# A change to a kernel

A Trainium2 kernel in Tile. Each change is traced through the code before it is run; then its result is given, and at the end why.

## The inputs

From the reference program:

~~~python
kernel_name = 'mk_decoder_preln_d2_seqx_r4_2c236e'
~~~

The reference program's inputs, by name, type and shape:

~~~text
x: float32 [2, 1024, 256]
ctx_768: float32 [2, 64, 192]
mask_BxS2_bk0: bool [2, 64]
L0_attn_ln1_g: float32 [256]
L0_attn_ln1_b: float32 [256]
L0_attn_wq: float32 [256, 256]
L0_attn_wk: float32 [256, 256]
L0_attn_wv: float32 [256, 256]
L0_attn_wo: float32 [256, 256]
L0_attn_bo: float32 [256]
L0_attn_ln2_g: float32 [256]
L0_attn_ln2_b: float32 [256]
L0_attn_w_ff1: float32 [256, 1024]
L0_attn_b_ff1: float32 [1024]
L0_attn_w_ff2: float32 [1024, 256]
L0_attn_b_ff2: float32 [256]
L0_attn_w_d: float32 [256, 256]
L0_attn_b_d: float32 [256]
L0_xattn_ln_x_g: float32 [192]
L0_xattn_ln_x_b: float32 [192]
L0_xattn_ln_l_g: float32 [256]
L0_xattn_ln_l_b: float32 [256]
L0_xattn_qn_g: float32 [64]
L0_xattn_kn_g: float32 [64]
L0_xattn_Wq: float32 [256, 256]
L0_xattn_Wkv: float32 [512, 192]
L0_xattn_Wlkv: float32 [512, 256]
L0_xattn_Wo: float32 [256, 256]
L0_xattn_bo: float32 [256]
L0_ffn_wf: float32 [256, 256]
L0_ffn_uf: float32 [256, 256]
L0_ffn_bf: float32 [256]
L0_ffn_wi: float32 [256, 256]
L0_ffn_ui: float32 [256, 256]
L0_ffn_bi: float32 [256]
L0_ffn_wc: float32 [256, 256]
L0_ffn_uc: float32 [256, 256]
L0_ffn_bc: float32 [256]
L0_ffn_wo: float32 [256, 256]
L0_ffn_uo: float32 [256, 256]
L0_ffn_bo: float32 [256]
L0_ffn_in_c: float32 [256]
L1_attn_Wqkv: float32 [16, 256, 48]
L1_attn_bqkv: float32 [16, 48]
L1_attn_Wout: float32 [256, 256]
L1_attn_bout: float32 [256]
L1_xattn_wq: float32 [256, 256]
L1_xattn_bq: float32 [256]
L1_xattn_wk: float32 [192, 256]
L1_xattn_bk: float32 [256]
L1_xattn_wv: float32 [192, 256]
L1_xattn_bv: float32 [256]
L1_xattn_wo: float32 [256, 256]
L1_xattn_bo: float32 [256]
L1_ffn_router_w: float32 [256, 8]
L1_ffn_w0_kernel: float32 [8, 256, 1368]
L1_ffn_w1_kernel: float32 [8, 256, 1368]
L1_ffn_wo_kernel: float32 [8, 1368, 256]
~~~

## The kernel

This version passes the check below. Parts that the changes do not touch are left out, as marked.

~~~python
from contextlib import ExitStack, contextmanager
from itertools import chain, zip_longest
import concourse.bass as bass
import concourse.tile as tile
from concourse import mybir
from concourse.masks import make_identity
from concourse._compat import with_exitstack
F32 = mybir.dt.float32
BF16 = mybir.dt.bfloat16
U8 = mybir.dt.uint8
AF = mybir.ActivationFunctionType
ALU = mybir.AluOpType
AX = mybir.AxisListType
P = 128
B, N, D = 2, 1024, 256
NT = B * N // P
TB = N // P
DC = D // P
CTX, CK, CP = 64, 192, 96
FF = 1024
EPS = 1e-5
NEG = -1e30
G, E, C, SG = 8, 8, 64, 256
# ... lines 24 to 37 left out
    plan, at = {}, 0
# ... lines 39 to 52 left out
        for name, (at, ch, cols) in plan.items()
    }
def drain(steps):
    for _ in steps:
        pass
class Core:
# ... lines 59 to 70 left out
    def t(self):
        return self.ps.tile([P, 512], F32, tag="t", bufs=self.count["t"], name="ps_t")
    def o(self):
        return self.ps.tile([P, 512], F32, tag="o", bufs=self.count["o"], name="ps_o")
    def small(self, shape, tag, bufs=4):
        return self.tiny.tile(shape, F32, tag=tag, bufs=bufs, name=tag)
    def evac(self, out, in_):
# ... lines 78 to 80 left out
        else:
            self.nc.scalar.copy(out, in_)
    def vec(self, name, i=0, parts=P):
        at = VEC[name][0] + i
        return self.vecs[:parts, at : at + 1]
    def affine(self, out, in_, scale, bias, kc):
        if kc % 2 == 0:
            self.nc.vector.tensor_scalar(out, in_, scale, bias, ALU.mult, ALU.add)
        else:
            self.nc.scalar.activation(out, in_, AF.Identity, bias=bias, scale=scale)
    def rsqrt(self, v, n, parts=P):
        nc = self.nc
        if n <= 8:
            y = self.small([P, n], f"rs_y{n}")
            nc.gpsimd.tensor_tensor(y[:parts], v, self.minus_half[:parts, :n], ALU.pow)
            return y
        sd = self.small([P, n], f"rs_sd{n}")
        y = self.small([P, n], f"rs_y{n}")
        t = self.small([P, n], f"rs_t{n}")
        nc.scalar.activation(sd[:parts], v, AF.Sqrt)
        nc.vector.reciprocal(y[:parts], sd[:parts])
        nc.vector.tensor_mul(t[:parts], y[:parts], y[:parts])
        nc.vector.tensor_mul(t[:parts], t[:parts], v)
        nc.vector.tensor_scalar(t[:parts], t[:parts], -0.5, 1.5, ALU.mult, ALU.add)
        nc.vector.tensor_mul(y[:parts], y[:parts], t[:parts])
        return y
    def ln_stats(self, rows, n, twice=False, parts=P):
        nc = self.nc
        st = self.small([P, n, 6], f"ln_st{n}")
        mv = self.small([P, n, 2], f"ln_mv{n}")
        for i in range(n):
            nc.vector.bn_stats(st[:parts, i, :], rows(i))
        for i in range(n):
            nc.vector.bn_aggr(mv[:parts, i, :], st[:parts, i, :])
        ve = self.small([P, n], f"ln_ve{n}")
        nc.vector.tensor_scalar_add(ve[:parts], mv[:parts, :, 1], EPS)
        r = self.rsqrt(ve[:parts], n, parts)
        if not twice:
            return mv, r
        u = self.small([P, n], f"ln_u{n}")
        nc.vector.tensor_mul(u[:parts], r[:parts], r[:parts])
        nc.vector.tensor_mul(u[:parts], u[:parts], mv[:parts, :, 1])
        nc.vector.tensor_scalar_add(u[:parts], u[:parts], EPS)
        r2 = self.rsqrt(u[:parts], n, parts)
        rr = self.small([P, n], f"ln_rr{n}")
        nc.vector.tensor_mul(rr[:parts], r2[:parts], r[:parts])
        return mv, r, rr
    def ln_apply(self, out, in_, mv, r, i):
        self.nc.vector.tensor_scalar(
            out, in_, mv[:, i, 0:1], r[:, i : i + 1], ALU.subtract, ALU.mult
        )
    def feature_major(self, rows, dst, put=None):
        for kc in range(DC):
            tb = self.t()
            for i in range(4):
                self.nc.tensor.transpose(tb[:, i * P : (i + 1) * P], rows(i)[:, kc * P : (kc + 1) * P], self.ident)
            if put is None:
                self.evac(dst[:, kc, :], tb)
            else:
                put(dst[:, kc, :], tb, kc)
# ... lines 141 to 143 left out
    def add_row(self, four, name):
        self.nc.gpsimd.tensor_tensor(four, four, self.row(name).unsqueeze(1).to_broadcast([P, 4, D]), ALU.add)
# ... lines 146 to 150 left out
def norm_rows(k, pool, x, g, twice=False, bufs=2):
    rows = lambda i: x[:, 4 * g + i, :]
    got = k.ln_stats(rows, 4, twice)
    r = got[-1]
    xh = pool.tile([P, 4, D], F32, tag="xh", bufs=bufs, name="xh")
    for i in range(4):
        k.ln_apply(xh[:, i, :], rows(i), got[0], r, i)
    return xh
class Linear:
# ... lines 160 to 169 left out
    def turned(self, rows, out, put):
        k = self.k
        for kc in range(DC):
            tb = k.t()
            for i in range(4):
                k.nc.tensor.transpose(tb[:, i * P : (i + 1) * P], rows[:, i, kc * P : (kc + 1) * P], k.ident)
            put(out[:, kc, :], tb, kc)
    def norm(self, b, half):
# ... lines 178 to 182 left out
        mv, r, rr = k.ln_stats(rows, 4, twice=True)
        xh = self.rows4("xh").rearrange("p (t d) -> p t d", d=D)
        for i in range(4):
            k.ln_apply(xh[:, i, :], rows(i), mv, rr, i)
        self.turned(
            xh, self.hT[b][:, :, half * 512 : (half + 1) * 512],
            lambda out, in_, kc: k.affine(out, in_, k.vec("ln1_g", kc), k.vec("ln1_b", kc), kc),
        )
        for i in range(4):
            k.ln_apply(self.h0[:, 4 * g + i, :], rows(i), mv, r, i)
    def keys(self, b):
        k, nc, w = self.k, self.k.nc, self.w
        scale = 64.0 ** -0.25
        hT = self.hT[b]
        kT = self.kT[b] = self.long("kT")
        for mc in range(DC):
# ... lines 199 to 208 left out
            m = k.small([P, 1], "k_m")
            nc.vector.tensor_reduce(m, s, AX.X, ALU.max, negate=True)
            nc.vector.tensor_scalar_mul(m, m, scale)
            nc.scalar.activation(
                kT[:, mc, :], s, AF.Exp, bias=m, scale=scale, accum_out=self.ksum[:, b, mc : mc + 1]
            )
        nc.vector.reciprocal(self.ksum[:, b, :], self.ksum[:, b, :])
# ... lines 216 to 229 left out
    def values(self, b):
        vr = self.vr[b] = self.own.tile([P, TB, D], F32, tag="vr", bufs=2, name="vr")
        for g in range(2):
            s = self.rows_of(b, g, "wv")
            self.k.nc.scalar.copy(vr[:, 4 * g : 4 * g + 4, :].rearrange("p t d -> p (t d)"), s)
    def queries(self, b):
        k, nc = self.k, self.k.nc
        scale = 64.0 ** -0.25
        qT = self.qT[b] = self.long("qT")
        for g in range(2):
# ... lines 240 to 242 left out
            m, sm = k.small([P, 16], "q_m"), k.small([P, 16], "q_s")
            nc.vector.tensor_reduce(m, s, AX.X, ALU.max)
            nc.vector.tensor_tensor(q3, s, m.unsqueeze(2).to_broadcast([P, 16, 64]), ALU.subtract)
            nc.scalar.activation(qe, qe, AF.Exp, scale=scale)
            nc.vector.tensor_reduce(sm, q3, AX.X, ALU.add)
            nc.vector.reciprocal(sm, sm)
            nc.vector.tensor_tensor(q3, q3, sm.unsqueeze(2).to_broadcast([P, 16, 64]), ALU.mult)
# ... lines 250 to 253 left out
    def context(self, b):
# ... lines 255 to 257 left out
        for at in range(0, TB, 4):
# ... lines 259 to 269 left out
        for pr in range(DC):
            for i in range(TB):
                nc.tensor.matmul(
                    t[:, pr * P : (pr + 1) * P],
                    lhsT=vr[:, i, pr * P : (pr + 1) * P],
                    rhs=krs[i // 4][:, i % 4, pr * P : (pr + 1) * P],
                    start=(i == 0),
                    stop=(i == TB - 1),
                )
        for hh in range(2):
            sl = slice(hh * 64, hh * 64 + 64)
            nc.vector.tensor_copy(c[sl, :, sl], t[sl, : DC * P].rearrange("p (r d) -> p r d", r=DC)[:, :, sl])
        t = k.t()
        for pr in range(DC):
            nc.tensor.matmul(
                t[:, pr * D : (pr + 1) * D], lhsT=c[:, pr, :], rhs=w["wo"][:, pr, :], start=True, stop=True
            )
        wc = self.wc[b] = self.own.tile([P, DC, D], F32, tag=f"wc{b}", bufs=1, name=f"wc{b}")
        sums = self.ksum[:, b, :]
        nc.vector.scalar_tensor_tensor(
            wc[:64, 0, :], t[:64, :D], sums[:64, 0:1], k.row("bo")[:64], ALU.mult, ALU.add
        )
        nc.vector.tensor_scalar_mul(wc[64:, 0, :], t[64:, :D], sums[64:, 0:1])
        nc.vector.tensor_scalar_mul(wc[:, 1, :], t[:, D:], sums[:, 1:2])
    def attend(self, b):
        k, nc = self.k, self.k.nc
        for g in range(2):
            s = k.s()
            for i in range(4):
                at = (4 * g + i) * P
                for pr in range(DC):
                    nc.tensor.matmul(
                        s[:, i * D : (i + 1) * D],
                        lhsT=self.qT[b][:, pr, at : at + P],
                        rhs=self.wc[b][:, pr, :],
                        start=(pr == 0),
                        stop=(pr == DC - 1),
# ... lines 307 to 309 left out
    def front(self, g):
# ... lines 311 to 313 left out
        mv, r = k.ln_stats(rows, 4)
        xh = self.four("xh").rearrange("p (t d) -> p t d", d=D)
        for i in range(4):
            k.ln_apply(xh[:, i, :], rows(i), mv, r, i)
        hT = self.ffT[g] = self.four("hT2").rearrange("p (c n) -> p c n", c=DC)
        self.turned(
            xh, hT, lambda out, in_, kc: k.affine(out, in_, k.vec("ln2_g", kc), k.vec("ln2_b", kc), kc)
        )
    def back(self, g):
# ... lines 323 to 336 left out
        for f2 in range(4):
            fT = self.pool.tile([P, 2, 512], F32, tag="fT", bufs=4, name="fT")
            for i in range(2):
                tb = k.t()
                fc = 2 * f2 + i
                for kc in range(DC):
                    nc.tensor.matmul(
                        tb,
# ... lines 345 to 349 left out
                nc.scalar.activation(fT[:, i, :], tb, AF.Gelu_apprx_tanh, bias=k.vec("b_ff1", fc))
# ... lines 351 to 364 left out
        oT = self.four("oT").rearrange("p (c n) -> p c n", c=DC)
        for dc in range(DC):
            nc.scalar.activation(
                oT[:, dc, :], out[:, dc * 512 : (dc + 1) * 512], AF.Identity, bias=k.vec("b_ff2", dc)
# ... lines 369 to 371 left out
        nc.vector.tensor_tensor(four, four, k.row("b_d").unsqueeze(1).to_broadcast([P, 4, D]), ALU.add)
        s = k.f()
        for i in range(4):
            for c in range(DC):
                nc.tensor.matmul(
                    s[:, i * D : (i + 1) * D],
                    lhsT=oT[:, c, i * P : (i + 1) * P],
# ... lines 379 to 384 left out
    def attention(self, own):
# ... lines 386 to 407 left out
        drain(self.back(0))
        self.attend(1)
    def rest(self):
        drain(self.back(1))
        for g in range(2, 4):
            self.front(g)
class Latent:
# ... lines 415 to 417 left out
    def __init__(self, k, x, wt, pool):
# ... lines 419 to 422 left out
        self.pair1 = tile("pair1", [P, P])
        self.pair1h = tile("pair1h", [P, P], BF16)
        self.ones_h = tile("ones_h", [P, P], BF16)
        self.ident_h = tile("ident_h", [P, P], BF16)
        nc.gpsimd.memset(self.pair1, 0.0)
        for hh in range(2):
            sl = slice(hh * 64, hh * 64 + 64)
            nc.gpsimd.memset(self.pair1[sl, sl], 1.0)
        nc.gpsimd.tensor_copy(self.pair1h, self.pair1)
        nc.gpsimd.memset(self.ones_h, 1.0)
        nc.gpsimd.tensor_copy(self.ident_h, k.ident)
        self.parts = []
        for i in range(2):
# ... lines 436 to 446 stand in the diff
        cr = tile("cr", [P, CK])
        nc.sync.dma_start(out=cr, in_=ctx)
        m8 = tile("m8", [P, B * CTX], U8)
        nc.sync.dma_start(out=m8, in_=mask[0].partition_broadcast(P))
        self.mrow = tile("mrow", [P, B, CTX])
        nc.vector.tensor_copy(self.mrow.rearrange("p b n -> p (b n)"), m8)
        nc.vector.tensor_scalar(self.mrow, self.mrow, 1.0, -NEG, ALU.subtract, ALU.mult)
        c8 = tile("c8", [P, B], U8)
        for hh in range(2):
            for b in range(B):
                nc.sync.dma_start(
                    out=c8[hh * 64 : hh * 64 + 64, b : b + 1],
# ... lines 459 to 462 left out
        nc.vector.tensor_scalar(self.mcol, self.mcol, 1.0, -NEG, ALU.subtract, ALU.mult)
# ... lines 464 to 467 left out
        mv, r = k.ln_stats(lambda i: cr, 1)
        nc.vector.tensor_scalar(cr, cr, mv[:, 0, 0:1], r[:, 0:1], ALU.subtract, ALU.mult)
        yield
        tb = k.t()
        for kc in range(2):
            nc.tensor.transpose(tb[:CP, kc * P : (kc + 1) * P], cr[:, kc * CP : (kc + 1) * CP], k.ident)
        xcT = tile("xcT", [CP, 2, B, 2, CTX])
        for kc in range(2):
            for d in range(2):
                k.affine(
                    xcT[:, kc, :, d, :],
                    tb[:CP, kc * P : (kc + 1) * P].rearrange("p (b n) -> p b n", b=B),
# ... lines 480 to 482 left out
        for b in range(B):
            tb = k.t()
            for kc in range(2):
                nc.tensor.matmul(
                    tb,
# ... lines 488 to 493 left out
            sq = pool.tile([P, D], F32, tag="cksq", bufs=2, name="cksq")
            nc.scalar.copy(kt, tb[:, :D])
            for hh in range(2):
                sl = slice(hh * 64, hh * 64 + 64)
                nc.vector.tensor_copy(
                    self.vbd[sl, b, :, hh, :],
                    tb[sl, D:].rearrange("p (r h d) -> p r h d", h=2, d=64)[:, :, hh, :],
                )
            yield
            nc.vector.tensor_mul(sq, kt, kt)
            ss = k.small([P, 4], "ss4")
            nc.vector.tensor_reduce(ss, sq.rearrange("p (h d) -> p h d", d=64), AX.X, ALU.add)
            nc.vector.tensor_scalar(ss, ss, 1.0 / 64, 1e-16, ALU.mult, ALU.max)
            ri = k.rsqrt(ss, 4)
            k3 = kt.rearrange("p (h d) -> p h d", d=64)
            nc.vector.tensor_tensor(k3, k3, ri.unsqueeze(2).to_broadcast([P, 4, 64]), ALU.mult)
            tb = k.t()
            for pr in range(2):
                nc.tensor.transpose(tb[:, pr * P : (pr + 1) * P], kt[:, pr * P : (pr + 1) * P], k.ident)
            for hh in range(2):
                sl = slice(hh * 64, hh * 64 + 64)
                nc.vector.tensor_scalar_mul(
                    self.kbd[sl, b, :, hh, :],
                    tb[sl, : 2 * P].rearrange("p (r d n) -> p r d n", r=2, d=2)[:, :, hh, :],
                    self.gk[sl],
                )
            yield
# ... lines 521 to 528 stand in the diff
                for i in range(4):
                    at = (kc * 4 + i) * P
                    nc.tensor.transpose(s[:, at : at + P], xh[:, i, kc * P : (kc + 1) * P], k.ident)
            for kc in range(DC):
                k.affine(
# ... lines 534 to 542 stand in the diff
                for kc in range(DC):
                    nc.tensor.matmul(
                        s[:, i * 512 : (i + 1) * 512],
                        lhsT=lnT[:, kc, (t + i) * P : (t + i + 1) * P],
                        rhs=w["qk"][:, kc, :],
                        start=(kc == 0),
                        stop=(kc == DC - 1),
                    )
# ... lines 551 to 558 stand in the diff
        vr = self.vr[b] = keep.tile([P, TB, D], F32, tag="vr", bufs=1, name="vr")
        for t in range(0, TB, 4):
            s = k.s()
            for i in range(4):
                for kc in range(DC):
                    nc.tensor.matmul(
                        s[:, i * D : (i + 1) * D],
                        lhsT=lnT[:, kc, (t + i) * P : (t + i + 1) * P],
                        rhs=w["v"][:, kc, :],
                        start=(kc == 0),
                        stop=(kc == DC - 1),
# ... lines 570 to 577 stand in the diff
                q3, q3, ri[:, t * 8 : (t + 4) * 8].unsqueeze(2).to_broadcast([P, 32, 64]), ALU.mult
            )
            yield
        for pr in range(2):
            u = 2 * b + pr
            for tiles, name, at, g in ((self.q, "qT", 0, self.gq), (self.kt, "kT", D, self.gk)):
                dst = tiles[u] = keep.tile([P, N], F32, tag=name, bufs=2, name=name)
                s = k.s()
                for t in range(TB):
                    nc.tensor.transpose(
                        s[:, t * P : (t + 1) * P], qk[:, t, at + pr * P : at + (pr + 1) * P], k.ident
                    )
                nc.scalar.activation(dst, s, AF.Copy, scale=g)
                if pr:
# ... lines 592 to 594 left out
    def maxima(self, u):
        k, nc, pool = self.k, self.k.nc, self.late
        b, pr = divmod(u, 2)
        q, kt = self.q[u], self.kt[u]
        part = pool.tile([P, 3, TB, 2], F32, tag="part", bufs=2, name="part")
        for j in range(2):
            s = k.s()
            for i in range(4):
                nc.tensor.matmul(
                    s[:, i * P : (i + 1) * P],
                    lhsT=q[:, (4 * j + i) * P : (4 * j + i + 1) * P],
                    rhs=self.kbd[:, b, pr].rearrange("p h n -> p (h n)"),
                    start=(i == 0),
                    stop=(i == 3),
                    skip_group_check=True,
                )
            s3 = s[:, :512].rearrange("p (g n) -> p g n", n=CTX)
            nc.vector.tensor_tensor(
                s3, s3, self.mrow[:, b].unsqueeze(1).to_broadcast([P, 8, CTX]), ALU.add
            )
            nc.vector.tensor_reduce(
                part[:, 2, 4 * j : 4 * j + 4, :].rearrange("p t h -> p (t h)"), s3, AX.X, ALU.max, negate=True
            )
            yield
        for qt in range(TB):
            for half in range(2):
                s = k.s()
                s3 = s.rearrange("p (h n) -> p h n", h=2)
                for hh in range(2):
                    rows = slice(hh * 64, hh * 64 + 64)
# ... lines 625 to 631 left out
                nc.vector.tensor_reduce(part[:, half, qt, :], s3, AX.X, ALU.max, negate=True)
                yield
        m = pool.tile([P, TB, 2], F32, tag="m", bufs=2, name="m")
        nc.vector.tensor_tensor(m, part[:, 0], part[:, 1], ALU.min)
        nc.vector.tensor_tensor(m, m, part[:, 2], ALU.min)
# ... lines 637 to 641 left out
    def augment(self, u):
        k, nc, pool = self.k, self.k.nc, self.late
        tb = k.t().bitcast(BF16)
        mp = self.parts[u % 2].rearrange("p t h c -> p t (h c)")
        for t in range(TB):
            nc.tensor.transpose(tb[:, t * P : (t + 1) * P], mp[:, t, :], self.ident_h)
        rows = self.rows[u] = pool.tile([P, N], BF16, tag="mrows", bufs=2, name="mrows")
        nc.vector.tensor_copy(rows, tb)
    def product(self):
        k, nc, pool = self.k, self.k.nc, self.late
        u, j, kk, first, last, pT, acc = self.waiting.pop(0)
        b, pr = divmod(u, 2)
        if first:
            self.o = k.o()
        if kk < TB:
            for hh in range(2):
                h = 2 * pr + hh
                nc.tensor.matmul(
                    self.o[hh * 64 : hh * 64 + 64, :],
                    lhsT=self.vr[b][:, kk, h * 64 : (h + 1) * 64],
                    rhs=pT[:, hh, :],
                    start=first,
                    stop=last,
                    skip_group_check=True,
                )
        else:
            nc.tensor.matmul(
                self.o, lhsT=self.vbd[:, b, pr].rearrange("p h d -> p (h d)"), rhs=pT[:, 0, :],
                start=first, stop=last, skip_group_check=True,
            )
            self.text_pT = pT
# ... lines 673 to 689 stand in the diff
        q, kt, rows = self.q[u], self.kt[u], self.rows[u]
        for j in range(2):
            cols = slice(j * 512, (j + 1) * 512)
            acc = pool.tile([P, 2, 512], F32, tag="acc", bufs=2, name="acc")
            for n, kk in enumerate([TB] + list(range(TB))):
                s = k.s()
                pT = pool.tile([P, 2, 512], F32, tag="pT", bufs=5, name="pT")
                if kk == TB:
                    nc.tensor.matmul(
                        s[:, :512], lhsT=self.kbd[:, b, pr].rearrange("p h n -> p (h n)"), rhs=q[:, cols],
                        start=True, stop=False,
                    )
                    nc.tensor.matmul(s[:, :512], lhsT=self.pair1h, rhs=rows[:, cols], start=False, stop=True)
                    nc.scalar.activation(pT[:, 0, :], s[:, :512], AF.Exp, bias=self.mcol[:, b : b + 1])
                else:
                    s3 = s.rearrange("p (h n) -> p h n", h=2)
                    for i in range(2):
                        for hh in range(2):
                            hr = slice(hh * 64, hh * 64 + 64)
                            nc.tensor.matmul(
                                s3[:, hh, :],
                                lhsT=self.ones_h[hr, :] if i else kt[hr, kk * P : (kk + 1) * P],
                                rhs=rows[hr, cols] if i else q[hr, cols],
                                start=(i == 0),
                                stop=(i == 1),
                            )
                    nc.scalar.activation(pT, s3, AF.Exp)
                    if n == 1:
                        before = pT
# ... lines 719 to 724 stand in the diff
                yield
    def finish(self, b):
        k, nc, x = self.k, self.k.nc, self.x
        for j in range(2):
            s = k.s()
            for i in range(4):
                for c in range(DC):
                    nc.tensor.matmul(
                        s[:, i * D : (i + 1) * D],
                        lhsT=self.oT[(b, j)][:, c, i * P : (i + 1) * P],
                        rhs=self.w["wo"][:, c, :],
                        start=(c == 0),
                        stop=(c == DC - 1),
                    )
            four = x[:, b * TB + 4 * j : b * TB + 4 * j + 4, :]
            nc.vector.tensor_tensor(four, four, s.rearrange("p (t d) -> p t d", t=4), ALU.add)
            yield
    def start(self, ctx, mask):
        text, prepare = self.text(ctx, mask), self.prepare(0)
        next(text)
# ... lines 745 to 747 left out
    def run(self, late):
        def drain(steps):
            for _ in steps:
                pass
        self.late, self.oT = late, {}
# ... lines 753 to 755 left out
        def max_step():
# ... lines 757 to 762 left out
            next(ahead)
            made += 1
            if i == n - 1:
                drain(ahead)
# ... lines 767 to 774 left out
        for u in range(units):
# ... lines 776 to 778 left out
            for i in range(n):
                if u == 2 and i == 4:
                    side = self.finish(0)
                if u != 0 or i < n - self.LEAD:
                    max_step()
                next(attend)
                next(side, None)
                if u + 1 < units and i == n - self.LEAD + 2:
                    self.augment(u + 1)
            drain(attend)
            if u == 0:
                drain(side)
                for _ in range(self.LEAD):
                    max_step()
# ... lines 793 to 799 stand in the diff
    with tc.tile_pool(name="cell", bufs=1) as pool:
        k.tiny = pool
        xT = pool.tile([P, DC, B * N], F32, tag="xT", bufs=1, name="xT")
        for g in range(NT // 4):
            xh = norm_rows(k, pool, x, g)
            k.feature_major(lambda i: xh[:, i, :], xT[:, :, g * 512 : (g + 1) * 512])
        gb = pool.tile([P, 3, DC], F32, tag="gb", bufs=1, name="gb")
        for gi, (u, bias) in enumerate((("uf", "bf"), ("ui", "bi"), ("uc", "bc"))):
            for mc in range(DC):
                o = k.o()
                for kc in range(DC):
                    nc.tensor.matmul(
# ... lines 812 to 817 left out
                nc.vector.tensor_add(gb[:, gi, mc : mc + 1], o[:, 0:1], k.vec(bias, mc))
        state = None
        for step in range(2):
            new = pool.tile([P, DC, N], F32, tag="state", bufs=2, name="state")
            for nb in range(2):
                cols = slice(nb * 512, (nb + 1) * 512)
                for mc in range(DC):
# ... lines 825 to 827 left out
                    for gi, (wn, un, bias) in enumerate((("wf", "uf", "bf"), ("wi", "ui", "bi"), ("wc", "uc", "bc"))):
# ... lines 829 to 840 left out
                        nc.scalar.activation(
                            gt, outs[gi], AF.Tanh if gi == 2 else AF.Sigmoid,
                            bias=k.vec(bias, mc) if step else gb[:, gi, mc : mc + 1],
# ... lines 844 to 850 left out
                    else:
                        nc.vector.scalar_tensor_tensor(
                            new[:, mc, cols], f, k.vec("in_c", mc), i, ALU.mult, ALU.add
                        )
            state = new
        for t in range(NT):
            rows = slice((t % TB) * P, (t % TB + 1) * P)
# ... lines 858 to 866 left out
class Causal:
# ... lines 868 to 870 left out
    def __init__(self, k, x, wt, pool):
# ... lines 872 to 876 left out
        at = VEC["sq_b"][0]
# ... lines 878 to 880 left out
        for i in range(2):
            m = pool.tile([P, TB, 4, 32], F32, tag=f"mneg{i}", bufs=1, name=f"mneg{i}")
# ... lines 883 to 888 left out
    def prepare(self, b):
        k, nc, pool, x = self.k, self.k.nc, self.pool, self.x
        xT = self.xT[b] = pool.tile([P, DC, N], F32, tag="xT", bufs=2, name="xT")
        vr = self.vr[b] = pool.tile([P, TB, 16, 32], F32, tag="vr", bufs=2, name="vr")
        nc.gpsimd.memset(vr, 0.0)
        nc.gpsimd.memset(vr[:, :, :, AUG], 1.0)
        for g in range(2):
            xh = norm_rows(k, pool, x, 2 * b + g, bufs=1)
# ... lines 897 to 899 left out
            for kc in range(DC):
                for i in range(4):
                    at = (kc * 4 + i) * P
                    nc.tensor.transpose(s[:, at : at + P], xh[:, i, kc * P : (kc + 1) * P], k.ident)
            nc.scalar.copy(xT[:, :, g * 512 : (g + 1) * 512], s.rearrange("p (c n) -> p c n", c=DC))
            yield
        for t in range(0, TB, 4):
# ... lines 907 to 916 left out
            nc.vector.tensor_tensor(
                vr[:, t : t + 4, :, :16],
                s.rearrange("p (t h d) -> p t h d", t=4, d=16),
                self.bv.rearrange("p (h d) -> p h d", d=16).unsqueeze(1).to_broadcast([P, 4, 16, 16]),
                ALU.add,
            )
            yield
    def project(self, u):
        k, nc, pool = self.k, self.k.nc, self.pool
        b, grp = divmod(u, 4)
        for name, tiles, bias, scale in (
            ("k", self.kt, k.vec("sk_b", grp), 1.0),
            ("q", self.q, self.qb[:, grp : grp + 1], 0.25),
        ):
# ... lines 931 to 941 left out
            nc.scalar.activation(dst, s, AF.Identity, bias=bias, scale=scale)
            yield
    def plan(self):
        b = []
        for j in range(2):
            for kk in list(range(4 * j, 4 * j + 4)) + list(range(4 * j)):
                b += [(j, kk, pr, max(0, kk * P - j * 512)) for pr in (1, 0)]
        left = [(qt, half, pr) for qt in range(TB) for half in range(qt // 4 + 1) for pr in range(2)]
        wide = lambda qt, half: min(512, (qt + 1) * P - half * 512)
        a = [None] * len(b)
        for i, (_, _, pr, q0) in enumerate(b):
            pick = next(e for e in left if wide(*e[:2]) == 512 - q0 and e[2] != pr)
# ... lines 954 to 956 left out
    def maxima(self, u):
        k, nc, pool = self.k, self.k.nc, self.pool
        q, kt, m = self.q[u], self.kt[u], self.mneg[u % 2]
        part = pool.tile([P, 2, 4, 4], F32, tag="part", bufs=2, name="part")
        for qt, half, pr, n in self.a:
# ... lines 962 to 964 left out
            for hh in range(2):
                rows = slice((2 * pr + hh) * 32, (2 * pr + hh) * 32 + 32)
# ... lines 967 to 973 left out
            if at + n == (qt + 1) * P:
                nc.vector.tensor_tensor(
                    s3[:, :, n - P : n],
                    s3[:, :, n - P : n],
                    k.causal.unsqueeze(1).to_broadcast([P, 2, P]),
                    ALU.add,
                )
            two = slice(2 * pr, 2 * pr + 2)
            out = m[:, qt, two, AUG] if qt < 4 else part[:, half, qt - 4, two]
            nc.vector.tensor_reduce(out, s3[:, :, :n], AX.X, ALU.max, negate=True)
            yield
        nc.vector.tensor_tensor(m[:, 4:, :, AUG], part[:, 0], part[:, 1], ALU.min)
    def augment(self, u):
# ... lines 987 to 989 left out
        for t in range(TB):
            nc.tensor.transpose(s[:, t * P : (t + 1) * P], m[:, t, :], k.ident)
        nc.vector.tensor_tensor(self.q[u], self.q[u], s, ALU.add)
    def product(self):
# ... lines 994 to 998 left out
        cols = slice(q0, 512) if first else slice(mid, 512) if self.half else slice(q0, mid)
        for hh in range(4):
            nc.tensor.matmul(
# ... lines 1002 to 1006 left out
                skip_group_check=True,
# ... lines 1008 to 1012 left out
        if last:
            nc.scalar.copy(oS[:, grp, j * 512 : (j + 1) * 512], self.o)
    def attend(self, u):
# ... lines 1016 to 1021 left out
        for j, kk, pr, q0 in self.b:
            if pr:
                pts = {}
            pT = pts[pr] = pool.tile([P, 2, 512], F32, tag="pT", bufs=7, name="pT")
            heads = []
            for hh in range(2):
                rows = slice((2 * pr + hh) * 32, (2 * pr + hh) * 32 + 32)
# ... lines 1029 to 1039 left out
            if kk >= 4 * j:
                nc.gpsimd.affine_select(
                    out=pT[:, :, q0 : q0 + P], in_=pT[:, :, q0 : q0 + P], compare_op=ALU.is_ge,
                    fill=0.0, base=0, pattern=[[0, 2], [1, P]], channel_multiplier=-1,
# ... lines 1044 to 1046 left out
            if pr == 0:
# ... lines 1048 to 1050 left out
    def finish(self, b):
        k, nc, pool, x = self.k, self.k.nc, self.pool, self.x
        oS = self.oS[b]
        for t in range(0, TB, 2):
            s = k.s()
            for i in range(2):
                for grp in range(4):
                    at = i * 512 + grp * P
                    nc.tensor.transpose(s[:, at : at + P], oS[:, grp, (t + i) * P : (t + i + 1) * P], k.ident)
            s3 = s.rearrange("p (t h d) -> p t h d", t=2, d=32)
            rd = k.small([P, 2, 16], "rd")
            nc.vector.reciprocal(rd, s3[:, :, :, AUG])
            y = pool.tile([P, 2, D], F32, tag="y", bufs=1, name="y")
            nc.vector.tensor_tensor(
                y.rearrange("p t (h d) -> p t h d", d=16),
                s3[:, :, :, :16],
                rd.unsqueeze(3).to_broadcast([P, 2, 16, 16]),
                ALU.mult,
            )
            yield
            s = k.s()
            for c in range(DC):
                for i in range(2):
                    at = (c * 2 + i) * P
                    nc.tensor.transpose(s[:, at : at + P], y[:, i, c * P : (c + 1) * P], k.ident)
            yT = pool.tile([P, DC, 2 * P], F32, tag="yT", bufs=2, name="yT")
            nc.scalar.copy(yT.rearrange("p c n -> p (c n)"), s[:, :512])
            yield
            for i in range(2):
                for c in range(DC):
                    nc.tensor.matmul(
                        s[:, 512 + i * D : 512 + (i + 1) * D],
                        lhsT=yT[:, c, i * P : (i + 1) * P],
                        rhs=self.w["wo"][:, c, :],
                        start=(c == 0),
                        stop=(c == DC - 1),
                    )
            two = x[:, b * TB + t : b * TB + t + 2, :]
            nc.vector.tensor_tensor(two, two, s[:, 512:].rearrange("p (t d) -> p t d", t=2), ALU.add)
            yield
    def run(self):
        def drain(steps):
            for _ in steps:
                pass
        drain(self.prepare(0))
        drain(self.project(0))
# ... lines 1097 to 1099 left out
        def max_step():
# ... lines 1101 to 1106 left out
            next(ahead)
            made += 1
            if i == n - 1:
                drain(ahead)
# ... lines 1111 to 1113 left out
        drain(self.project(1))
# ... lines 1115 to 1117 left out
        for u in range(units):
# ... lines 1119 to 1122 left out
            for i in range(n):
                if u == 4 and i == 4:
                    side = self.finish(0)
                max_step()
                next(attend)
                if i in (10, 14):
                    next(project, None)
                if i % 3 == 2:
                    next(side, None)
                if u + 1 < units and i == n - self.LEAD + 1:
                    self.augment(u + 1)
            drain(attend)
            drain(project)
            if u == 1:
                drain(side)
        while self.waiting:
            self.product()
        drain(side)
        drain(self.finish(1))
# ... lines 1142 to 1145 left out
class Cross:
    def __init__(self, k, x, wt, pool):
# ... lines 1148 to 1153 left out
        for base, step, mult in ((0, -16, 1), (15, 16, -1)):
            nc.gpsimd.affine_select(
                out=self.own, in_=self.own, compare_op=ALU.is_ge, fill=0.0, base=base,
                pattern=[[step, 8], [0, CTX]], channel_multiplier=mult,
# ... lines 1158 to 1162 left out
        self.to_heads = tile("to_heads", [P, 8, 32])
        nc.gpsimd.memset(self.to_heads, 0.0)
        flat = self.to_heads.rearrange("p j n -> p (j n)")
        for hh in range(2):
            for at in (hh, hh + 16):
                nc.gpsimd.memset(flat[hh * 64 : hh * 64 + 64, at : at + 239 : 34], 1.0)
        self.to_rows = tile("to_rows", [P, DC, 8, 16])
        nc.gpsimd.memset(self.to_rows, 1.0)
        for q in range(4):
            part = self.to_rows[q * 32 : q * 32 + 32]
            for sign in (1, -1):
                nc.gpsimd.affine_select(
                    out=part, in_=part, compare_op=ALU.is_ge, fill=0.0, base=0,
                    pattern=[[-8 * sign, DC], [-sign, 8], [0, 16]], channel_multiplier=sign,
                )
        self.parts = []
        for hh in range(2):
# ... lines 1180 to 1183 left out
        at = VEC["xq_b"][0]
        nc.vector.tensor_scalar_mul(self.qb, k.vecs[:, at : at + 2], 0.25)
        self.q, self.xh = {}, {}
    def text(self, ctxT):
# ... lines 1188 to 1202 left out
        for b in range(B):
# ... lines 1204 to 1221 left out
            for c in range(DC):
                nc.vector.scalar_tensor_tensor(
                    self.keys[:, b, c],
                    s[:, c * CTX : (c + 1) * CTX].unsqueeze(1).to_broadcast([P, 8, CTX]),
                    k.vec("xk_b", c), self.own, ALU.add, ALU.mult,
                )
            for hh in range(2):
                rows = slice(hh * 64, hh * 64 + 64)
                of = lambda t: t.rearrange("p (c g h d) -> p c g h d", c=DC, h=2, d=16)[:, :, :, hh, :]
                nc.vector.tensor_tensor(
                    self.values[rows, b, :, :, hh, :], of(s[rows, 512 : 512 + D]), of(bv[rows]), ALU.add
                )
            yield
    def norm(self, u):
        k, nc, pool = self.k, self.k.nc, self.pool
        four = self.x[:, 4 * u : 4 * u + 4, :]
        st = k.small([P, 4, 6], "st", 2)
        mv = k.small([P, 4, 2], "mv", 2)
        ve = k.small([P, 4], "ve", 2)
        for i in range(4):
            nc.vector.bn_stats(st[:, i, :], four[:, i, :])
            if i % 2:
                yield
        for i in range(4):
            nc.vector.bn_aggr(mv[:, i, :], st[:, i, :])
        nc.vector.tensor_scalar_add(ve, mv[:, :, 1], EPS)
        r = k.rsqrt(ve, 4)
        yield
        xh = self.xh[u] = pool.tile([P, 4, D], F32, tag="xh", bufs=2, name="xh")
        for i in range(4):
            k.ln_apply(xh[:, i, :], four[:, i, :], mv, r, i)
# ... lines 1253 to 1256 left out
    def front(self, u):
        k, nc, pool = self.k, self.k.nc, self.pool
        b = u // 2
        xh = self.xh.pop(u)
        s = k.s()
        for kc in range(DC):
            for i in range(4):
                at = (kc * 4 + i) * P
                nc.tensor.transpose(s[:, at : at + P], xh[:, i, kc * P : (kc + 1) * P], k.ident)
        xT = pool.tile([P, DC, 512], F32, tag="xT", bufs=2, name="xT")
        nc.scalar.copy(xT, s.rearrange("p (c n) -> p c n", c=DC))
# ... lines 1268 to 1279 left out
        nc.vector.tensor_scalar(q[:, 0, :], s[:, :512], k.vec("xq_b", 0), 0.25, ALU.add, ALU.mult)
        nc.scalar.activation(q[:, 1, :], s[:, 512:], AF.Identity, bias=self.qb[:, 1:2], scale=0.25)
        yield
        m = pool.tile([P, 4, 16], F32, tag="m", bufs=2, name="m")
        for i in range(4):
# ... lines 1285 to 1293 left out
            nc.vector.tensor_reduce(
                m[:, i, :], s.rearrange("p (h n) -> p h n", n=CTX), AX.X, ALU.max, negate=True
            )
            if i == 3:
                mp = self.parts[u % 2]
                for part in range(3):
                    nc.vector.tensor_copy(mp[:, :, :, part], m)
                    if part < 2:
                        nc.vector.tensor_tensor(m, m, mp[:, :, :, part], ALU.subtract)
            yield
    def back(self, u):
# ... lines 1305 to 1307 left out
        tb = k.t().bitcast(BF16)
        mp = self.parts[u % 2].rearrange("p t h d -> p t (h d)")
        for c in range(DC):
            for i in range(4):
                at = (c * 4 + i) * P
                nc.tensor.transpose(tb[:, at : at + P], mp[:, i, c * P : (c + 1) * P], self.ident_h)
        rows = pool.tile([P, DC, 512], BF16, tag="mrows", bufs=2, name="mrows")
        nc.vector.tensor_copy(rows.rearrange("p c n -> p (c n)"), tb)
        yield
        pTs = []
        for c in range(DC):
            pair = [k.s(), k.s()]
            for i in range(2):
                for g in range(4):
                    gr = slice(g * 32, g * 32 + 32)
# ... lines 1323 to 1335 left out
        s, sums = k.s(), k.t()
# ... lines 1337 to 1346 left out
        nc.scalar.copy(os.rearrange("p c n -> p (c n)"), s)
        yield
        for c in range(DC):
            for g in range(4):
                for t in range(4):
                    nc.tensor.matmul(
                        sums[t * 32 : t * 32 + 32, :P],
                        lhsT=self.to_heads[:, 4 * c + g, :],
# ... lines 1355 to 1358 left out
        rs = pool.tile([P, P], F32, tag="rs", bufs=2, name="rs")
        nc.vector.reciprocal(rs, sums[:, :P])
# ... lines 1361 to 1363 left out
        for c in range(DC):
            for t in range(4):
                tr = slice(t * 32, t * 32 + 32)
                at = t % 2 * 512 + c * P
                nc.tensor.matmul(
                    pair[t // 2][:, at : at + P],
                    lhsT=self.to_rows[tr, c].rearrange("p h d -> p (h d)"),
                    rhs=rs[tr, :],
# ... lines 1372 to 1374 left out
        for i in range(2):
            of = lambda v: v[:, :, i * D : (i + 1) * D].rearrange("p c (t n) -> p c t n", n=P)
            nc.vector.tensor_tensor(
                of(yT), of(os), pair[i].rearrange("p (t m n) -> p m t n", t=2, n=P)[:, :DC], ALU.mult
# ... lines 1379 to 1391 left out
        nc.vector.tensor_tensor(four, four, s.rearrange("p (t d) -> p t d", t=4), ALU.add)
        yield
    def run(self, ctxT):
        def drain(steps):
            for _ in steps:
                pass
        units = 2 * B
        text = self.text(ctxT)
        next(text)
        drain(self.norm(0))
        drain(text)
        front = self.front(0)
        next(front)
        next(front)
        drain(self.norm(1))
        drain(front)
        before = iter(())
        for u in range(units):
# ... lines 1410 to 1412 left out
            for step in "bfbfbnfofbnfnbfbn":
                next({"b": back, "f": front, "n": norm, "o": before}[step], None)
            for steps in (front, norm):
                drain(steps)
            before = back
        drain(before)
# ... lines 1419 to 1422 left out
class Experts:
# ... lines 1424 to 1448 left out
    def first_max(self, v, mask, best, tmp):
        nc = self.k.nc
        nc.vector.tensor_reduce(best, v, AX.X, ALU.max)
        nc.vector.tensor_tensor(tmp, v, best.unsqueeze(2).to_broadcast([P, NT, E]), ALU.is_equal)
        nc.vector.tensor_mul(tmp, tmp, self.rank)
        m = self.r.tile([P, NT], F32, tag="fm", bufs=2, name="fm")
        nc.vector.tensor_reduce(m, tmp, AX.X, ALU.max)
        nc.vector.tensor_tensor(mask, tmp, m.unsqueeze(2).to_broadcast([P, NT, E]), ALU.is_equal)
    def route(self, x, xn, pool, fp):
# ... lines 1458 to 1465 left out
        for g in range(NT // 4):
            rows = lambda i: x[:, 4 * g + i, :]
            mv, rs = k.ln_stats(rows, 4)
            for i in range(4):
                k.ln_apply(xn[:, 4 * g + i, :], rows(i), mv, rs, i)
# ... lines 1471 to 1483 left out
        nc.gpsimd.iota(self.rank, pattern=[[0, NT], [-1, E]], base=E, channel_multiplier=0,
                       allow_small_or_imprecise_dtypes=True)
        base = r("base")
        nc.gpsimd.iota(base, pattern=[[0, NT], [C, E]], base=0, channel_multiplier=0,
                       allow_small_or_imprecise_dtypes=True)
        bc = lambda v: v.unsqueeze(2).to_broadcast([P, NT, E])
# ... lines 1490 to 1492 left out
        nc.vector.tensor_reduce(mx, lg3, AX.X, ALU.max)
        nc.vector.tensor_tensor(raw, lg3, bc(mx), ALU.subtract)
        nc.scalar.activation(raw, raw, AF.Exp)
        nc.vector.tensor_reduce(sm, raw, AX.X, ALU.add)
        nc.vector.reciprocal(sm, sm)
        nc.vector.tensor_tensor(raw, raw, bc(sm), ALU.mult)
        g1, g2 = self.gates
        self.first_max(raw, m1, g1, tmp)
        nc.vector.tensor_scalar(rest, m1, -1.0, 1.0, ALU.mult, ALU.add)
# ... lines 1502 to 1504 left out
        def before(mask):
            tb = k.t()
            out = tb[:, : NT * E].rearrange("p (h g e) -> p h g e", h=2, e=E)
            nc.tensor.matmul(out[:, 0], lhsT=k.strict, rhs=flat(mask)[:, 0], start=True, stop=True)
            nc.tensor.matmul(out[:, 1], lhsT=k.strict, rhs=flat(mask)[:, 1], start=True, stop=False)
            nc.tensor.matmul(out[:, 1], lhsT=k.ones, rhs=flat(mask)[:, 0], start=False, stop=True)
# ... lines 1511 to 1513 left out
        tb = k.t()
        tot = tb[:, : G * E].rearrange("p (g e) -> p g e", e=E)
        nc.tensor.matmul(tot, lhsT=k.ones, rhs=flat(m1)[:, 0], start=True, stop=False)
        nc.tensor.matmul(tot, lhsT=k.ones, rhs=flat(m1)[:, 1], start=False, stop=True)
        cnt = fp.tile([P, G, E], F32, tag="cnt", bufs=1, name="cnt")
        nc.vector.tensor_scalar_min(cnt, tot, float(C))
        for i, (m, gate, slot) in enumerate(zip((m1, m2), self.gates, self.slots)):
            if i:
                nc.vector.tensor_tensor(
                    flat(pos), before(m2), cnt.unsqueeze(1).to_broadcast([P, 2, G, E]), ALU.add
# ... lines 1524 to 1541 left out
    def combine(self, cp, cT, t):
# ... lines 1543 to 1550 left out
        tb = k.t()
# ... lines 1552 to 1557 left out
    def run_in(self, pool, x, out):
# ... lines 1559 to 1563 left out
        nc.gpsimd.iota(self.iota[1].rearrange("p (q h c) -> p q h c", h=2, c=C),
                       pattern=[[2 * C, E // 2], [-C, 2], [1, C]], base=C, channel_multiplier=0,
# ... lines 1566 to 1591 left out
        with tc.tile_pool(name="moe_hid", bufs=1) as hp:
            for e in range(E):
# ... lines 1594 to 1612 left out
                for sp in range(2):
                    o = k.o()
                    for i in range(2):
                        st = 2 * sp + i
# ... lines 1617 to 1652 left out
def decoder_kernel(ctx: ExitStack, tc: tile.TileContext, a, out):
    nc = tc.nc
    const = ctx.enter_context(tc.tile_pool(name="const", bufs=1))
# ... lines 1656 to 1666 left out
    k.ones = const.tile([P, P], F32, tag="ones", name="ones")
    nc.gpsimd.memset(k.ones, 1.0)
    k.ones_row = k.ones[0:1, :]
    k.minus_half = const.tile([P, 8], F32, tag="minus_half", name="minus_half")
# ... lines 1671 to 1740 left out
    for name, (at, ch, cols) in plan.items():
# ... lines 1742 to 1752 left out
def _arrays(i):
    import numpy as np
    i = {n: np.asarray(v) for n, v in i.items()}
    A, X, R, S, Y, M = "L0_attn_", "L0_xattn_", "L0_ffn_", "L1_attn_", "L1_xattn_", "L1_ffn_"
    wqkv = i[S + "Wqkv"].transpose(1, 0, 2)
    bqkv = i[S + "bqkv"]
    sq, sk, sv = (wqkv[:, :, n * 16 : n * 16 + 16].reshape(D, D) for n in range(3))
# ... lines 1760 to 1769 left out
    for n, (at, cols) in VEC.items():
        v = vec[n].reshape(cols, -1).T
        vecs[: v.shape[0], at : at + cols] = v
    row = {
        "bo": i[A + "bo"], "b_d": i[A + "b_d"], "xa_bo": i[X + "bo"],
        "cell_bo": i[R + "bo"], "bout": i[S + "bout"], "xb_bo": i[Y + "bo"], "sv_b": bv, "xv_b": i[Y + "bv"],
    }
# ... lines 1777 to 1817 left out
~~~

## The check

Each version is built for the chip and then run in the instruction-level simulator with its race detector on. The run must end, and the outputs must be finite and agree with the reference within bounds. A version can fail by a data race, a semaphore race, a deadlock, NaN or inf, wrong values, a read of memory that it has not written, or a refusal by the build. The simulator fills memory that was never written with NaN and refuses most reads of bytes that still belong to an earlier tile. Tile gives a tile its slot at its first write; tiles of one tag take their slots in the order in which the code first writes them, while other ready work may be reordered; a deadlock over slots is found when the kernel is built.

## Change 1, to the kernel above

~~~diff
--- before.py
+++ after.py
@@ -436,11 +436,24 @@
             m = tile(f"mparts{i}", [P, TB, 2, 64], BF16)
             nc.gpsimd.memset(m, 0.0)
             self.parts.append(m)
+        self.to_heads = tile("to_heads", [P, 48])
+        nc.gpsimd.memset(self.to_heads, 0.0)
+        nc.gpsimd.memset(self.to_heads[:, 16:32], 1.0)
+        self.to_rows = tile("to_rows", [P, 2, 64])
+        nc.gpsimd.memset(self.to_rows, 1.0)
+        for q in range(4):
+            part = self.to_rows[q * 32 : q * 32 + 32]
+            for sign in (1, -1):
+                nc.gpsimd.affine_select(
+                    out=part, in_=part, compare_op=ALU.is_ge, fill=0.0, base=0,
+                    pattern=[[-16 * sign, 2], [0, 64]], channel_multiplier=sign,
+                )
         self.gk = k.vec("kn_g")
         self.gq = tile("gq", [P, 1])
         nc.vector.tensor_scalar_mul(self.gq, k.vec("qn_g"), 0.125)
         self.q, self.kt, self.vr, self.rows = {}, {}, {}, {}
         self.waiting = []
+        self.undivided = None
     def text(self, ctx, mask):
         k, nc, pool, w = self.k, self.k.nc, self.pool, self.w
         tile = lambda name, shape, dt=F32: pool.tile(shape, dt, tag=name, bufs=1, name=name)
@@ -521,8 +534,31 @@
     def prepare(self, b):
         k, nc, pool, x, w = self.k, self.k.nc, self.pool, self.x, self.w
         lnT = pool.tile([P, DC, N], F32, tag="lnT", bufs=1, name="lnT")
+        st, mv = k.small([P, TB, 6], "pr_st", 1), k.small([P, TB, 2], "pr_mv", 1)
+        u, rr, nm = (k.small([P, TB], f"pr_{n}", 1) for n in ("u", "rr", "nm"))
+        for i in range(TB):
+            nc.vector.bn_stats(st[:, i, :], x[:, 8 * b + i, :])
+            if i == 3:
+                yield
+        for i in range(TB):
+            nc.vector.bn_aggr(mv[:, i, :], st[:, i, :])
+        nc.vector.tensor_scalar_add(u, mv[:, :, 1], EPS)
+        r = k.rsqrt(u, TB)
+        yield
+        nc.vector.tensor_mul(u, r, r)
+        nc.vector.tensor_mul(u, u, mv[:, :, 1])
+        nc.vector.tensor_scalar_add(u, u, EPS)
+        r2 = k.rsqrt(u, TB)
+        yield
+        nc.vector.tensor_mul(rr, r2, r)
+        nc.vector.scalar_tensor_tensor(nm, mv[:, :, 0], -1.0, rr, ALU.mult, ALU.mult)
         for g in range(2):
-            xh = norm_rows(k, pool, x, 2 * b + g, twice=True, bufs=1)
+            xh = pool.tile([P, 4, D], F32, tag="xh", bufs=1, name="xh")
+            for i in range(4):
+                j = 4 * g + i
+                nc.scalar.activation(
+                    xh[:, i, :], x[:, 8 * b + j, :], AF.Identity, bias=nm[:, j : j + 1], scale=rr[:, j : j + 1]
+                )
             yield
             s = k.s()
             for kc in range(DC):
@@ -534,9 +570,10 @@
                     lnT[:, kc, g * 512 : (g + 1) * 512], s[:, kc * 512 : (kc + 1) * 512],
                     k.vec("ln_l_g", kc), k.vec("ln_l_b", kc), kc,
                 )
-            yield
+        yield
         qk = pool.tile([P, TB, 512], F32, tag="qk", bufs=1, name="qk")
-        ss = pool.tile([P, TB * 8], F32, tag="ss", bufs=2, name="ss")
+        ss = pool.tile([P, TB * 8], F32, tag="ss", bufs=1, name="ss")
+        ri = pool.tile([P, TB * 8], F32, tag="ri", bufs=1, name="ri")
         for t in range(0, TB, 2):
             s = k.s()
             for i in range(2):
@@ -551,8 +588,11 @@
             sq = pool.tile([P, 1024], F32, tag="sq", bufs=1, name="sq")
             nc.scalar.activation(sq, s, AF.Square)
             nc.scalar.copy(qk[:, t : t + 2, :].rearrange("p t n -> p (t n)"), s)
-            nc.vector.tensor_reduce(
-                ss[:, t * 8 : (t + 2) * 8], sq.rearrange("p (h d) -> p h d", d=64), AX.X, ALU.add
+            two = ss[:, t * 8 : (t + 2) * 8]
+            nc.vector.tensor_reduce(two, sq.rearrange("p (h d) -> p h d", d=64), AX.X, ALU.add)
+            nc.vector.tensor_scalar(two, two, 1.0 / 64, 1e-16, ALU.mult, ALU.max)
+            nc.gpsimd.tensor_tensor(
+                ri[:, t * 8 : (t + 2) * 8], two, k.minus_half[:, 0:1].to_broadcast([P, 16]), ALU.pow
             )
             yield
         keep = self.late if b else pool
@@ -570,8 +610,6 @@
                     )
             nc.scalar.copy(vr[:, t : t + 4, :].rearrange("p t d -> p (t d)"), s)
             yield
-        nc.vector.tensor_scalar(ss, ss, 1.0 / 64, 1e-16, ALU.mult, ALU.max)
-        ri = k.rsqrt(ss, TB * 8)
         for t in range(0, TB, 4):
             q3 = qk[:, t : t + 4, :].rearrange("p t (h d) -> p (t h) d", d=64)
             nc.vector.tensor_tensor(
@@ -673,17 +711,36 @@
         if not last:
             return
         sums = k.t()
-        nc.tensor.matmul(sums, lhsT=self.pair1, rhs=self.text_pT[:, 0, :], start=True, stop=False, skip_group_check=True)
-        for hh in range(2):
-            nc.tensor.matmul(
-                sums[hh * 64 : hh * 64 + 64, :], lhsT=k.ones[:, :64], rhs=acc[:, hh, :],
-                start=False, stop=True, skip_group_check=True,
-            )
+        for i in range(3):
+            lhsT = (self.pair1[:, 48:80], self.to_heads[:, 16:48], self.to_heads[:, 0:32])[i]
+            rhs = (self.text_pT[:, 0, :], acc[:, 0, :], acc[:, 1, :])[i]
+            for t in range(4):
+                nc.tensor.matmul(
+                    sums[t * 32 : t * 32 + 32, :P], lhsT=lhsT, rhs=rhs[:, t * P : (t + 1) * P],
+                    start=(i == 0), stop=(i == 2),
+                )
         if pr == 0:
             self.oT[(b, j)] = pool.tile([P, 2, 512], F32, tag=f"oT{j}", bufs=1, name=f"oT{j}")
-        rs = pool.tile([P, 512], F32, tag="rs", bufs=2, name="rs")
-        nc.vector.reciprocal(rs, sums)
-        nc.vector.tensor_tensor(self.oT[(b, j)][:, pr, :], self.o, rs, ALU.mult)
+        out = self.oT[(b, j)][:, pr, :]
+        nc.scalar.copy(out, self.o)
+        rs = pool.tile([P, P], F32, tag="rs", bufs=2, name="rs")
+        nc.vector.reciprocal(rs, sums[:, :P])
+        self.undivided = (out, rs)
+    def divide(self):
+        if self.undivided is None:
+            return
+        k, nc = self.k, self.k.nc
+        out, rs = self.undivided
+        self.undivided = None
+        tb = k.t()
+        for t in range(4):
+            tr = slice(t * 32, t * 32 + 32)
+            nc.tensor.matmul(
+                tb[:, t * P : (t + 1) * P],
+                lhsT=self.to_rows[tr].rearrange("p h d -> p (h d)"), rhs=rs[tr, :],
+                start=True, stop=True,
+            )
+        nc.vector.tensor_tensor(out, out, tb, ALU.mult)
     def attend(self, u):
         k, nc, pool = self.k, self.k.nc, self.late
         b, pr = divmod(u, 2)
@@ -719,6 +776,7 @@
                     else:
                         add = nc.gpsimd if n % 2 else nc.vector
                         add.tensor_tensor(acc, before if n == 2 else acc, pT, ALU.add)
+                self.divide()
                 self.waiting.append((u, j, kk, n == 0, n == TB, pT, acc))
                 if len(self.waiting) > self.LAG:
                     self.product()
@@ -793,7 +851,10 @@
         while self.waiting:
             self.product()
         drain(side)
-        drain(self.finish(1))
+        finish = self.finish(1)
+        next(finish)
+        self.divide()
+        drain(finish)
 def recurrent_cell(k, x, wt):
     nc, tc = k.nc, k.tc
     w = views(wt, W_CELL)
~~~

### Trace

1. The diff, hunk by hunk.
- Hunk 1 (`Latent.__init__`): new SBUF tiles `to_heads` [128, 48] and `to_rows` [128, 2, 64], filled by GpSimd `memset` and `affine_select`; `undivided = None`.
- Hunk 2 (`prepare`): statistics for 8 row tiles at once in `pr_st`, `pr_mv`, `pr_u`, `pr_rr`, `pr_nm`; `rsqrt` with n = 8; `xh` written by ScalarE; three new `yield`s.
- Hunk 3: one `yield` leaves the `g` loop; `ss` becomes `bufs=1`; new `ri` [128, 64].
- Hunk 4: clamp and GpSimd `pow` per 16 columns into `ri`.
- Hunk 5: the whole-tile clamp and `rsqrt(ss, 64)` are removed.
- Hunk 6 (`product`): sums packed into `sums[:, :128]` (PSUM tag `t`); `self.o` copied undivided; `rs` shrinks to [128, 128]; new `divide` with four matmuls into one `tb = k.t()`.
- Hunk 7: `self.divide()` in each `attend` step.
- Hunk 8: `next(finish)` comes before the last `self.divide()`.

2. `to_rows`. The `affine_select` pair keeps an element where `p - 16*h >= 0` and `16*h - p >= 0`, so p = 16h. The slice-per-quadrant form matches the one in `Cross`, so p is taken as local to `part`. Then partition 32q has ones in columns 0..63 and partition 32q+16 has ones in columns 64..127. Both tiles are fully memset before any read, and all operands are SBUF, which GpSimd may touch.

3. Statistics in `prepare`. `u = var + EPS`, `r = u^-0.5` through `minus_half[:parts, :8]`, and that tile is [P, 8], so n = 8 fits. The tag `rs_y8` has `bufs=4`, so `r` and `r2` are live together without a slot wait. `rr = r2*r` and `nm = -mean*rr`, so `x*rr + nm = (x - mean)*rr`, which is the old `ln_apply`. Row index `8*b + 4*g + i` equals the old `4*(2b+g) + i`. The values agree.

4. `ri`. For t = 0, 2, 4, 6 the slices are 0:16, 16:32, 32:48, 48:64, so all 64 columns are written before the read `ri[:, t*8:(t+4)*8]`. The clamp at 1e-16 precedes each `pow`, which keeps the result finite. With `bufs=1`, batch 1 writes `ss` and `ri` only after batch 0's readers, which were emitted earlier, so no slot cycle forms. `prepare` gains three yields and loses one. The lines that pace it (745 to 747, 776 to 778) are left out.

5. Packed sums. `pair1[:, 48:80]`: columns 0..15 of the slice are ones on partitions 0..63 (head 0), and columns 16..31 are ones on partitions 64..127 (head 1). `to_heads[:, 16:48]` has ones in columns 0..15 and is paired with `acc[:, 0, :]`. `to_heads[:, 0:32]` has ones in columns 16..31 and is paired with `acc[:, 1, :]`. So partition 32t+m holds the denominator of head m // 16 for queries 128t..128t+127.

6. Do four open groups in the one bank of `sums` clear each other? For t = 0..3 the outputs are partitions 0:32, 32:64, 64:96 and 96:128. The Trainium skill, PSUM — Partial Sum Buffer, states that a starting matmul clears bits only in the quadrants it writes and that groups in different quadrants of a bank are independent. Each operand spans 128 partitions, so these are column tiles. All of `sums[:, :P]` is written with positive values before `reciprocal`. The new lines drop `skip_group_check=True`, which the old lines carried; whether interleaved groups are accepted without it is not shown.

7. The matmuls of `divide`. `tb` is [128, 512] fp32, which is 2048 bytes per partition, one bank.
- t = 0: operands on partitions 0:32, output columns 0:128.
- t = 1: operands on 32:64, columns 128:256.
- t = 2: operands on 64:96, columns 256:384.
- t = 3: operands on 96:128, columns 384:512.
The operand start partition fixes the row tile, so these are four different row tiles. Each writes all 128 partitions, all four quadrants, of the same bank. The arithmetic is right: column block t receives `rs[32t]` on partitions 0..63 and `rs[32t+16]` on 64..127.

8. Does anything order those four writes? The same PSUM page states that different row tiles may not use one bank at the same time, that software has to synchronise them, and that such writes raise the collision error from 4 fp32 columns upward; here each has 128. The Trainium skill, TensorE: Matmul & The Clock Gate, states that matmuls start and end in program order but that different row groups run concurrently, a few nanoseconds apart. Tile gives two TensorE instructions queue order only. All four read `rs` from the one `reciprocal`, and no wait separates them. The passing `Cross.back` spreads its four over `pair[t // 2]` at `t % 2 * 512`, four distinct banks. This is a PSUM bank conflict, present in every effective `divide` call, first after the last product of u = 0, j = 0.

9. Can a pending division be overwritten? In `attend`, `divide` runs at each step before at most one `product`, and last products of successive `j` lie 9 steps apart. A pending pair is therefore consumed one step after it is set. In the final `while self.waiting` loop, the (u = 3, j = 0) product could still be waiting only for a large `LAG`; `pT` has `bufs=5`, which bounds it below 9. `finish(0)` starts at `u == 2 and i == 4`, and whether `oT[(0, 1)]` is divided by then depends on `LAG`, whose line is left out.

10. The tail. `next(finish)` runs j = 0, reading `oT[(1, 0)]`, whose two halves were divided inside `attend(2)` and `attend(3)`. The pending pair is `oT[(1, 1)][:, 1, :]`, divided by `self.divide()` before `drain(finish)` reads it for j = 1. That order is sound. `nc.scalar.copy(out, self.o)` reads PSUM on ScalarE, a legal operand, and the multiply in `divide` has one PSUM input.

11. Weighing. Values, coverage and slots close in steps 2 to 5 and 10. The group check in step 6 and the `LAG` timing in step 9 remain only possible. The printed lines show one fault that holds on every schedule: four row tiles writing one bank in `tb[:, t * P : (t + 1) * P]` with only queue order between them. The expected first failure is a PSUM bank conflict reported as a data race at the first effective `divide`.

Verdict before the run: it fails with a data race (chance of passing: 12 in 100).

### Result

The version failed with a data race.

~~~text
PsumBankConflict: PSUM bank conflict (core 0): PE WRITE(ps_t_1774) and the earlier PE WRITE(ps_t_1774) both use PSUM bank 6, partitions 0-31, and nothing orders them: the earlier instruction is PE instruction #786 and engine PE is only synchronized with PE instructions through #769. PSUM collision: two Tensor Engine matmuls from different row tiles (stationary operands at SBUF partitions 0 and 32, tiling mode 32x128) write the same PSUM bank quadrant (partitions 0-127 and 0-127) without ordering. The PE array runs different row tiles of one tiling mode concurrently; on trn2 this is NRT error 1004 (PSUM_COLLISION) at 4 or more fp32 columns per matmul and silently wrong sums at 1-2 columns.
Prior Instruction I-1775 :  PE Matmult wait:S[DVE_49]>=345 out=[dt.float32@ps_t_1774_set:[[512, 128], [1, 128]]] in=[dt.float32@rs_1749_set:[[128, 32], [1, 128]], dt.float32@to_rows_785_set:[[128, 32], [1, 128]]] start_tensor_calc=True stop_tensor_calc=True tile_size=(32, 128) tile_position=(0, 0) 
Current Instruction I-1776 :  PE Matmult out=[dt.float32@ps_t_1774_set+128:[[512, 128], [1, 128]]] in=[dt.float32@rs_1749_set+4096:[[128, 32], [1, 128]], dt.float32@to_rows_785_set+4096:[[128, 32], [1, 128]]] start_tensor_calc=True stop_tensor_calc=True tile_size=(32, 128) tile_position=(32, 0) 
~~~

## Trying a fix

Steps 7 and 8 found this: `ps_t_1774` is `tb` in `divide`, and I-1775 and I-1776 are its t = 0 and t = 1 matmuls at `tile_position` (0, 0) and (32, 0), both in bank 6. Masked full-height weights give one row tile without more PSUM.

~~~diff
--- before.py
+++ after.py
@@ -440,13 +440,11 @@
         nc.gpsimd.memset(self.to_heads, 0.0)
         nc.gpsimd.memset(self.to_heads[:, 16:32], 1.0)
-        self.to_rows = tile("to_rows", [P, 2, 64])
+        self.to_rows = tile("to_rows", [P, 8, 64])
         nc.gpsimd.memset(self.to_rows, 1.0)
-        for q in range(4):
-            part = self.to_rows[q * 32 : q * 32 + 32]
-            for sign in (1, -1):
-                nc.gpsimd.affine_select(
-                    out=part, in_=part, compare_op=ALU.is_ge, fill=0.0, base=0,
-                    pattern=[[-16 * sign, 2], [0, 64]], channel_multiplier=sign,
-                )
+        for sign in (1, -1):
+            nc.gpsimd.affine_select(
+                out=self.to_rows, in_=self.to_rows, compare_op=ALU.is_ge, fill=0.0, base=0,
+                pattern=[[-16 * sign, 8], [0, 64]], channel_multiplier=sign,
+            )
         self.gk = k.vec("kn_g")
         self.gq = tile("gq", [P, 1])
@@ -735,8 +733,7 @@
         tb = k.t()
         for t in range(4):
-            tr = slice(t * 32, t * 32 + 32)
             nc.tensor.matmul(
                 tb[:, t * P : (t + 1) * P],
-                lhsT=self.to_rows[tr].rearrange("p h d -> p (h d)"), rhs=rs[tr, :],
+                lhsT=self.to_rows[:, 2 * t : 2 * t + 2].rearrange("p h d -> p (h d)"), rhs=rs,
                 start=True, stop=True,
             )
~~~

All four matmuls now contract over 128 partitions, so they share one row tile and queue order suffices. Block 2t + h of `to_rows` is one only at partition 32t + 16h, so the values stay the same, provided all of `rs` is finite, which the positive sums give. `to_rows` grows by 1536 bytes per partition; the smaller `rs` and the dropped `rsqrt(ss, TB * 8)` tiles probably leave room. A later fault over `LAG` timing stays possible but unlikely. Chance of passing: 86 in 100.

The patched version passed the check.

The run confirms that the patched version builds and passes; it was not run on a chip. The patch cures the fault: one row tile remains, and queue order suffices. It takes 1536 more bytes per partition for `to_rows`, and keeps the packed sums and the late division. Spreading the outputs over separate banks, as `Cross.back` does, is another place to mend. The two hunks were not tested apart.

## Why change 1 failed

The rule comes from the message and from the Trainium skill, PSUM — Partial Sum Buffer: different row tiles of one tiling mode may not write one bank quadrant without synchronisation, and disjoint columns do not help.

Before the change `product` had no such writes. Its sums used full-height operands, `self.pair1` and `k.ones[:, :64]`, and `rs` was multiplied in directly with no further matmul.

A chip would meet the same fault (not run): 128 columns exceed the 4 from which error 1004 is raised.

The trace in hindsight. Steps 7 and 8 decided it, and they hold: four operand start partitions, one 2048-byte bank, queue order only.

Step 2 took p as local to `part` by analogy with `Cross`. The patched version drops these slices, so its pass does not test that reading on this tile. Step 8's four banks rest on a left-out definition of `pair`.

The doubt of step 6 is settled: the patched version passed with the packed sums without `skip_group_check=True`. Steps 4 and 9 rested on left-out pacing lines and `LAG`; the patched version leaves that code unchanged, so they close for the simulator only. The trace named no second fault.

To carry over. When a change adds matmuls whose operands are partition slices in different row tiles, list the PSUM bank and quadrants each writes. With no wait between them, writes from different row tiles of one tiling mode to one bank quadrant can collide even at disjoint columns; TensorE queue order alone does not separate them.
